# A change to a kernel

A Trainium2 kernel in raw Bass. Each change is traced through the code before it is run; then its result is given, and at the end why.

## The inputs

From the reference program:

~~~python
kernel_name = 'mk_flamingo_gated_d1_seqx_r4_1cbab5'
~~~

The reference program's inputs, by name, type and shape:

~~~text
x: float32 [2, 1024, 256]
ctx_1024: float32 [2, 64, 256]
g_xattn: float32 [1]
g_ffn: float32 [1]
L0_xattn_Wq: float32 [256, 1024]
L0_xattn_Wk: float32 [256, 1024]
L0_xattn_Wv: float32 [256, 1024]
L0_xattn_Wo: float32 [1024, 256]
L0_xattn_bo: float32 [256]
L0_ffn_gate_w: float32 [256, 8]
L0_ffn_w1: float32 [8, 256, 1024]
L0_ffn_b1: float32 [8, 1024]
L0_ffn_w2: float32 [8, 1024, 256]
L0_ffn_b2: float32 [8, 256]
~~~

## The kernel

This version passes the check below. Parts that the changes do not touch are left out, as marked.

~~~python
import concourse.bass as bass
from concourse import mybir
from contextlib import ExitStack
def gated_cross_attention_moe_kernel(nc, x, ctx_tokens, g_xattn, g_ffn, Wq, Wk, Wv, Wo, bo,
                                     gate_w, w1, b1, w2, b2, out):
    f32 = mybir.dt.float32
    f32r = mybir.dt.float32r
    u32 = mybir.dt.uint32
    i32 = mybir.dt.int32
    ALU = mybir.AluOpType
    ACT = mybir.ActivationFunctionType
    AX = mybir.AxisListType.X
    ds = bass.ds
    P = 128
    B, S, D = x.shape
    M = ctx_tokens.shape[1]
    HD = Wq.shape[1]
    DH = 64
    H = HD // DH
    E, _, F = w1.shape
    TOP = 2
    NT = B * S // P
    TB = S // P
    KD = D // P
    NP = HD // P
    NF = F // P
    HM = H * M
    CH = 512
    NCH = S // CH
    BANK = 512
    NQ = B * TOP
    SCALE = DH ** -0.5
    EPS = 1e-5
    LEAD, LAG = 2, 3
    assert 2 * DH == P and 2 * M == P and B * M == P and TOP == 2 and NCH == 2 and KD == 2
    x_rows = x.rearrange("b (p t) d -> p b t d", t=TB)
    out_rows = out.rearrange("(b p t) d -> p b t d", b=B, t=TB)
    cursor = [(nc.sbuf_base + 63) // 64 * 64]
    def place(name, shape, dtype=f32, at=None):
        size = 4
        for n in shape[1:]:
            size *= n
        offset = cursor[0] if at is None else at[0]
        t = nc.alloc_sbuf_tensor_at(name, shape, dtype, offset=offset)
        (cursor if at is None else at)[0] = offset + (size + 31) // 32 * 32
        return t
    xt = place("xt", [P, NT, D])
    ident = place("ident", [P, P])
# ... lines 49 to 76 left out
    share = place("share", [P, TOP])
    mix = place("mix", [P, TOP + 1, E])
    b1T = place("b1T", [P, E, NF])
    b2T = place("b2T", [P, E, KD])
    b1m = place("b1m", [P, TOP, NF, E])
    b2m = place("b2m", [P, KD, E])
    ones_row = place("ones_row", [1, P])
    iota = place("iota", [P, E])
    b1sel = place("b1sel", [P, B, TOP, NF])
    b2sel = place("b2sel", [P, B, KD])
    swt = place("swt", [P, NQ])
    bo_row = place("bo_row", [1, D])
    warm_w = place("warm_w", [P, P])
    warm = place("warm", [1, 2])
    cursor[0] = (cursor[0] + 63) // 64 * 64
    first = [cursor[0]]
    wq_sb = place("wq_sb", [P, KD, HD], at=first)
    wk_sb = place("wk_sb", [P, KD, HD], at=first)
    wv_sb = place("wv_sb", [P, KD, HD], at=first)
    wo_sb = place("wo_sb", [P, NP, D], at=first)
    wqT = place("wqT", [P, NP, D], at=first)
    kT_sb = place("kT_sb", [P, NP, B, M], at=first)
    vT_sb = place("vT_sb", [P, NP, B, M], at=first)
    ctx_sb = place("ctx_sb", [P, D], at=first)
    ctxT = place("ctxT", [P, KD, P], at=first)
    first2 = [cursor[0]]
    stage_w1 = [place("stage_w1_0", [P, KD, F], at=first2)]
    stage_w2 = [place("stage_w2_0", [P, NF, D], at=first2)]
    w1_hi = [place("w1_hi_0", [P, KD, F], f32r, at=first2)]
    w1_lo = [place("w1_lo_0", [P, KD, F], f32r, at=first2)]
    w2_hi = [place("w2_hi_0", [P, NF, D], f32r, at=first2)]
    w2_lo = [place("w2_lo_0", [P, NF, D], f32r, at=first2)]
    first3 = [first2[0]]
    oT = place("oT", [P, KD, S], at=first2)
# ... lines 111 to 130 left out
    w1_lo.append(place("w1_lo_1", [P, KD, F], f32r, at=second2))
    w2_hi.append(place("w2_hi_1", [P, NF, D], f32r, at=second2))
    w2_lo.append(place("w2_lo_1", [P, NF, D], f32r, at=second2))
    gel = place("gel", [P, 4, CH], at=sx_home)
    h_hi = place("h_hi", [P, 4, CH], f32r, at=second2)
    h_lo = place("h_lo", [P, 4, CH], f32r, at=third)
    assert second2[0] <= third[0] and third[0] <= second[0]
    def as_f32(ap):
        return ap.bitcast(f32)
    stack = ExitStack()
    with stack:
        ps = stack.enter_context(nc.psum_tensor("ps", [P, 8, BANK], f32))
        def sem(name):
            return stack.enter_context(nc.semaphore(name))
        ld_ctx, ld_wv, ld_wo = (sem("ld_" + n) for n in ("ctx", "wv", "wo"))
        ld_wq = [sem(f"ld_wq_{i}") for i in range(2)]
        ld_wk = [sem(f"ld_wk_{i}") for i in range(2)]
        ld_x = [sem(f"ld_x_{i}") for i in range(3)]
        ld_g, ld_bo, ld_gate, ld_b12 = sem("ld_g"), sem("ld_bo"), sem("ld_gate"), sem("ld_b12")
        ident_ready, zeros_ready, rows_ready = sem("ident_ready"), sem("zeros_ready"), sem("rows_ready")
        warm_ready, guess_ready = sem("warm_ready"), sem("guess_ready")
        tanh_done, tg_spread, tg_ready = sem("tanh_done"), sem("tg_spread"), sem("tg_ready")
        grp_done, grp_act, grp_dve = sem("grp_done"), sem("grp_act"), sem("grp_dve")
        grp_hi = sem("grp_hi")
        stats_done, ln_step, pool_step = sem("stats_done"), sem("ln_step"), sem("pool_step")
        ln_ready, xc_ready = sem("ln_ready"), sem("xc_ready")
        xn_ready, xT_done, xhi_ready, xlo_ready = (
            sem(n) for n in ("xn_ready", "xT_done", "xhi_ready", "xlo_ready"))
        scores_done, head_done, max_done, sub_done, exp_done, sum_done, recip_done, mul_done = (
            sem(n) for n in ("scores_done", "head_done", "max_done", "sub_done", "exp_done", "sum_done",
                             "recip_done", "mul_done"))
        pT_done, phi_ready, plo_ready, out_done, x1_done = (
            sem(n) for n in ("pT_done", "phi_ready", "plo_ready", "out_done", "x1_done"))
        y_ready, yT_done, yhi_ready, ylo_ready = (
            sem(n) for n in ("y_ready", "yT_done", "yhi_ready", "ylo_ready"))
        rep_ready, logits_done, idx_ready, gap_ready, gap_done, sel_ready = (
            sem(n) for n in ("rep_ready", "logits_done", "idx_ready", "gap_ready", "gap_done", "sel_ready"))
        y_rstd = sem("y_rstd")
        staged_w1 = [sem("staged_w1_0"), sem("staged_w1_1")]
        staged_half = [sem("staged_half_0"), sem("staged_half_1")]
        staged_w2 = [sem("staged_w2_0"), sem("staged_w2_1")]
        w_hi_done, w_lo_done = sem("w_hi_done"), sem("w_lo_done")
        h_done, gelu_done, hhi_ready, hlo_ready, w2_done = (
            sem(n) for n in ("h_done", "gelu_done", "hhi_ready", "hlo_ready", "w2_done"))
        FREE_BANKS, FREE_GELS, FREE_SPLITS = 2, 4, 4
        PIECES0 = 4
        Y1_AT = 4
        MEANS_AT, LOGITS_AT, SHARES_AT = Y1_AT + TB, Y1_AT + TB + 1, Y1_AT + TB + 2
        LOGITS = [2, 7]
        EARLY = {NT: (0, 1), NT + 1: (2,)}
        EARLY_BANK = [2, 3, 7]
        OWN_BANK = 5
        def behind(q, c):
            return 4 if q == 0 and c == 0 else 2
        def staged(q):
            return 16 * (q // TOP + q % TOP)
        PIECES = [0, 0, 0, 0, 2, 1, 1, 1, 1, 2, 2, 1, 2, 1, 2, 0]
        assert sum(PIECES) == len(PIECES) == NCH * NF
        def pieces(q, c, f):
            if q + 1 == NQ:
                return []
            if q > 0:
                return [(c, f)]
            n = c * NF + f
            return [(i // NF, i % NF) for i in range(sum(PIECES[:n]), sum(PIECES[:n + 1]))]
        FINISH_AT = (1, 1)
        def back_pair(c, f):
            return {(0, 1): 0, (0, 2): 1, (0, 3): 2, (0, 4): 3, (1, 3): 4, (1, 4): 5}.get((c, f))
        def sum_is_through(eng, b, c):
            eng.wait_ge(w2_done, ((b * TOP + TOP - 1) * NCH + c + 1) * NF + FREE_SPLITS)
            if b > 0:
                eng.wait_ge(oTT_done, (b - 1) * (TB // 2) + (c + 1) * (TB // 2 // NCH))
        def over_chunks(eng, q, body):
            if q in (0, NQ - 1):
                for c in range(NCH):
                    body(c)
            else:
                with eng.Fori(0, NCH) as c:
                    body(c)
        oT0_ready, oT1_ready, oTT_done, x2_done, stored = (
            sem(n) for n in ("oT0_ready", "oT1_ready", "oTT_done", "x2_done", "stored"))
        A0, V0 = [("A", i) for i in range(8)], [("vT", 0), ("vT", 1)] + [("VW", i) for i in range(4)]
        LATE = {5: ("VW", 4), 7: ("VW", 6)}
        late_groups = [(kind, i + odd) for kind, i in LATE.values() for odd in range(2)]
        setup_groups = [("ctxT", 0), ("kT", 0), ("kT", 1)] + [("wqT", i) for i in range(4)]
        groups = setup_groups + A0 + V0 + late_groups
        number = {g: n for n, g in enumerate(groups)}
        GRP_BANK = dict(zip(groups, [0, 1, 2, 3, 4, 5, 6, 0, 1, 2, 3, 4, 5, 6, 1, 2, 3, 4, 5, 0, 6] + [0, 1] * len(LATE)))
        assert all(s % 2 == 1 for s in LATE)
        GRP_BEFORE = {g: next((h for h in reversed(groups[:n]) if GRP_BANK[h] == GRP_BANK[g]), None)
                      for n, g in enumerate(groups)}
        ACT_READS = [("kT", 0), ("wqT", 0), ("wqT", 1), ("wqT", 2), ("vT", 0)]
        reader = {}
        counts = {"act": 0, "dve": 0}
        for kind, i in groups:
            who = "act" if (kind, i) in ACT_READS else "dve"
            counts[who] += 1
            reader[(kind, i)] = (who, counts[who])
        HI_AT = {g: n + 1 for n, g in enumerate(g for g in groups if g[0] in ("A", "VW"))}
        def a_part(w, i):
            half, ct, odd = i // 4, i // 2 % 2, i % 2
            return w[:, ct, :].rearrange("p (b u m x) -> p u m b x", b=B, u=4, x=M)[:, 2 * half + odd, :, :, :]
        def wait_group_read(eng, kind, i):
            who, n = reader[(kind, i)]
            eng.wait_ge(grp_act if who == "act" else grp_dve, n)
        STEPS = list(range(-LEAD, NT + LAG))
        Y_WITH_X = {8: 0, 9: 1, 10: 2, 11: 3, 12: 4, 13: 6}
        Y_AFTER = {12: 5, 13: 7}
        ROUTE0 = 14
        Y_PARTS = [(0, 4), (4, 8), (8, 12), (12, 16)]
        X_PARTS = [(0, TB // 2), (TB // 2, TB), (TB, NT)]
        def run_steps(step):
            for s in STEPS:
                step(s, s % 2)
        def active(t):
            return 0 <= t < NT
        def wait_pos(eng, s, v):
            if v > 0:
                eng.wait_ge(s, v)
        block = stack.enter_context(nc.Block())
        @block.sync
        def _(sp):
            def load_x(i, b, t0, t1):
                sp.dma_start(xt[:, b * TB + t0:b * TB + t1, :], x_rows[:, b, t0:t1, :]).then_inc(ld_x[i], 16)
            sp.dma_start(ctx_sb[:, :], ctx_tokens.rearrange("b m d -> (b m) d")).then_inc(ld_ctx, 16)
            sp.dma_start(wk_sb[:, :, 0:HD // 2], Wk.rearrange("(k p) n -> p k n", p=P)[:, :, 0:HD // 2]).then_inc(ld_wk[0], 16)
            load_x(0, 0, 0, TB // 2)
            for half in range(2):
                cols = slice(half * HD // 2, (half + 1) * HD // 2)
                sp.dma_start(wq_sb[:, :, cols], Wq.rearrange("(k p) n -> p k n", p=P)[:, :, cols]).then_inc(ld_wq[half], 16)
            sp.dma_start(wv_sb[:, :, :], Wv.rearrange("(k p) n -> p k n", p=P)).then_inc(ld_wv, 16)
            load_x(1, 0, TB // 2, TB)
            sp.dma_start(wo_sb[:, :, :], Wo.rearrange("(k p) n -> p k n", p=P)).then_inc(ld_wo, 16)
            load_x(2, 1, 0, TB)
            sp.dma_start(gate_sb[:, :, :], gate_w.rearrange("(k p) e -> p k e", p=P)).then_inc(ld_gate, 16)
            sp.dma_start(b1T[:, :, :], b1.rearrange("e (f p) -> p e f", p=P), allow_slow_non_contiguous=True).then_inc(ld_b12, 16)
            sp.dma_start(b2T[:, :, :], b2.rearrange("e (k p) -> p e k", p=P), allow_slow_non_contiguous=True).then_inc(ld_b12, 16)
            sp.wait_ge(grp_done, len(groups))
            for q in range(NQ):
                b, slot = q // TOP, q % TOP
                if q < TOP:
                    sp.wait_ge(*((x1_done, 1) if slot == 0 else (scores_done, NT)))
                else:
                    sp.wait_ge(w_lo_done, PIECES0 + 2 * NCH * NF * (q - TOP))
                sp.wait_ge(idx_ready, b + 1)
                e = sp.value_load(idx[0:1, b, slot:slot + 1], min_val=0, max_val=E - 1)
                w1_e = w1[ds(e, 1), :, :].rearrange("o (k p) n -> p (o k) n", p=P)
                if q == 0:
                    for half in range(2):
                        cols = slice(half * F // 2, (half + 1) * F // 2)
                        sp.dma_start(stage_w1[slot][:, :, cols], w1_e[:, :, cols]).then_inc(staged_half[half], 16)
                else:
                    sp.dma_start(stage_w1[slot][:, :, :], w1_e).then_inc(staged_w1[slot], 16)
                sp.dma_start(stage_w2[slot][:, :, :],
                             w2[ds(e, 1), :, :].rearrange("o (k p) n -> p (o k) n", p=P)).then_inc(staged_w2[slot], 16)
            for i in range(NT // 2):
                b, t = i * 2 // TB, i * 2 % TB
                sp.wait_ge(x2_done, i + 1)
                sp.dma_start(out_rows[:, b, t:t + 2, :], xt[:, i * 2:i * 2 + 2, :]).then_inc(stored, 16)
            sp.wait_ge(stored, 16 * (NT // 2))
        @block.gpsimd
        def _(pool):
            nc.gpsimd.memset(ident[:, :], 0.0).then_inc(zeros_ready, 1)
            pool.wait_ge(zeros_ready, 1)
            nc.gpsimd.affine_select(out=ident[:, :], in_=ident[:, :], compare_op=ALU.not_equal, fill=1.0,
                                    base=0, pattern=[[-1, P]], channel_multiplier=1).then_inc(ident_ready, 1)
            nc.gpsimd.memset(ones_row[:, :], 1.0).then_inc(rows_ready, 1)
            for e in range(E):
                last = nc.gpsimd.memset(iota[:, e:e + 1], float(e))
            last.then_inc(rows_ready, 1)
            pn = [0]
            def link(ins):
                pn[0] += 1
                ins.then_inc(pool_step, 1)
                pool.wait_ge(pool_step, pn[0])
            def newton(t0, t1, rstd, var, guess):
                r, n = rstd[:, t0:t1], t1 - t0
                v, u = ve_p[:, 0:n], nu_p[:, 0:n]
                tt, ts = nc.gpsimd.tensor_tensor, nc.gpsimd.tensor_scalar
                pool.wait_ge(guess_ready, guess)
                link(ts(v, var[:, t0:t1], -0.5, None, ALU.mult))
                for _ in range(3):
                    link(tt(u, v, r, ALU.mult))
                    link(tt(u, u, r, ALU.mult))
                    link(ts(u, u, 1.5, None, ALU.add))
                    link(tt(r, u, r, ALU.mult))
            def y_rstds(i):
                newton(*Y_PARTS[i], rstd2, ve_y, len(X_PARTS) + i + 1)
                pool.sem_inc(y_rstd, 1)
# ... lines 320 to 343 left out
            run_steps(step)
            pool.wait_ge(sel_ready, 1)
            for t in range(TB, NT):
                if t == Y_PARTS[3][0]:
# ... lines 348 to 355 left out
        def _(act):
# ... lines 357 to 360 left out
            def y_high(t, bank, c0, until):
                act.wait_ge(yT_done, until)
                for k in range(KD):
                    last = nc.scalar.activation(yT_hi[:, k, t * P:(t + 1) * P],
                                                ps[:, bank, c0 + k * P:c0 + (k + 1) * P],
                                                ACT.Copy, accum_out=ysum[:, k, t:t + 1])
                last.then_inc(yhi_ready, 1)
            def route(b):
                act.wait_ge(gap_ready, b + 1)
                nc.scalar.activation(gap[:, 1:2], gap[:, 0:1], ACT.Tanh, scale=0.5 / S).then_inc(gap_done, 1)
            def w1_high(half):
                cols = slice(half * F // 2, (half + 1) * F // 2)
                act.wait_ge(staged_half[half], 16)
                nc.scalar.activation(w1_hi[0][:, :, cols], stage_w1[0][:, :, cols], ACT.Copy).then_inc(w_hi_done, 1)
            def w2_high(half):
                rows = slice(half * NF // 2, (half + 1) * NF // 2)
                act.wait_ge(staged_w2[0], 16)
                act.wait_ge(sel_ready, 1)
                nc.scalar.activation(w2_hi[0][:, rows, :], stage_w2[0][:, rows, :], ACT.Copy,
                                     scale=swt[:, 0:1]).then_inc(w_hi_done, 1)
# ... lines 381 to 384 left out
            def group(kind, i):
                n = number[(kind, i)]
                bank = ps[:, GRP_BANK[(kind, i)], :]
                if kind in ("kT", "vT"):
                    act.wait_ge(grp_done, n + 1)
                    dst = kT_sb if kind == "kT" else vT_sb
                    nc.scalar.activation(dst[:, 4 * i:4 * i + 4, :, :].rearrange("p m b j -> p (m b j)"), bank, ACT.Copy,
                                         scale=SCALE if kind == "kT" else 1.0).then_inc(grp_act, 1)
                if kind == "wqT":
                    act.wait_ge(grp_done, n + 1)
# ... lines 395 to 405 left out
            def x_high(t):
                act.wait_ge(xT_done, t + 1)
                wait_pos(act, scores_done, t - 1)
                nc.scalar.activation(xT_hi[:, t % 2, :, :], ps[:, 7, 0:D].rearrange("p (k i) -> p k i", k=KD),
                                     ACT.Copy).then_inc(xhi_ready, 1)
# ... lines 411 to 419 left out
            def heads(t):
                par = t % 2
                act.wait_ge(max_done, t + 1)
                wait_pos(act, pT_done, 2 * (t - 1))
                for h in range(H // 2, H):
                    c0 = h * M
                    last = nc.scalar.activation(sx[:, par, c0:c0 + M], ps[:, 2 * par + 1, c0 - BANK:c0 - BANK + M],
                                                ACT.Exp, bias=mx[:, par, h:h + 1],
                                                accum_out=sm[:, par, h:h + 1])
                last.then_inc(head_done, 1)
# ... lines 430 to 471 left out
            run_steps(step)
            def finish(b, c):
                sum_is_through(act, b, c)
                nc.scalar.activation(oT[:, 0, c * CH:(c + 1) * CH], ps[:, 2 * c, :], ACT.Identity,
                                     bias=b2sel[:, b, 0:1]).then_inc(oT0_ready, 1)
            act.sem_inc(gelu_done, FREE_BANKS)
            for q in range(NQ):
# ... lines 479 to 482 left out
                if slot == TOP - 1 and b + 1 < B:
                    act.wait_ge(sel_ready, b + 2)
                def chunk(c):
                    for f in range(NF):
                        n = (c + q * NCH) * NF + f
                        act.wait_ge(h_done, n + 1)
                        act.wait_ge(hlo_ready, n + 1)
                        h_bank = EARLY_BANK[f] if q == 0 and c == 0 and f < 3 else 4 + f % 2
                        nc.scalar.activation(gel[:, f % 4, :], ps[:, h_bank, :], ACT.Gelu,
                                             bias=b1sel[:, b, slot, f:f + 1]).then_inc(gelu_done, 1)
                        if q == 0 and n == 2:
                            w2_high(1)
                        if q == 0 and n == SHARES_AT:
                            route(1)
                        for pc, pf in pieces(q, c, f):
                            nxt = 1 - slot
                            if pf == 0:
                                act.wait_ge(w2_done, q * NCH * NF + FREE_SPLITS)
                                act.wait_ge(staged_w1[nxt], staged(q + 1))
                                act.wait_ge(staged_w2[nxt], ((q + 1) // TOP + 1) * 16)
                            nc.scalar.activation(w1_hi[nxt][:, ds(pc, 1), pf * P:(pf + 1) * P],
                                                 stage_w1[nxt][:, ds(pc, 1), pf * P:(pf + 1) * P],
                                                 ACT.Copy).then_inc(w_hi_done, 1)
                            nc.scalar.activation(w2_hi[nxt][:, pf, ds(pc * P, P)], stage_w2[nxt][:, pf, ds(pc * P, P)],
                                                 ACT.Copy, scale=swt[:, q + 1:q + 2]).then_inc(w_hi_done, 1)
                        if q == 0:
                            if 0 <= n - Y1_AT < TB:
                                t = TB + n - Y1_AT
                                y_high(t, 6 + t % 2, 0, t + 1)
                        if q == NQ - 1 and (c, f) == FINISH_AT:
                            finish(B - 1, 0)
                over_chunks(act, q, chunk)
            finish(B - 1, 1)
        @block.vector
        def _(dve):
            ln = [0]
            def link(ins):
                ln[0] += 1
                ins.then_inc(ln_step, 1)
                dve.wait_ge(ln_step, ln[0])
            def norm(t0, t1, mean, rstd, var, parts=range(4)):
                tiles, n = slice(t0, t1), t1 - t0
                me, ce, mo, co = (stats1[:, tiles, i] for i in (1, 2, 4, 5))
                m, r = mean[:, tiles], rstd[:, tiles]
                v, d, u = var[:, tiles], dm[:, 0:n], nu[:, 0:n]
                tt, ts, stt = nc.vector.tensor_tensor, nc.vector.tensor_scalar, nc.vector.scalar_tensor_tensor
                if 0 in parts:
                    tt(d, me, mo, ALU.subtract)
                    tt(m, me, mo, ALU.add)
                    link(tt(v, ce, co, ALU.add))
                    ts(m, m, 0.5, None, ALU.mult)
                    tt(d, d, d, ALU.mult)
                    link(ts(v, v, 1.0 / D, EPS, ALU.mult, ALU.add))
                    link(stt(v, d, 0.25, v, ALU.mult, ALU.add))
                    link(ts(r.bitcast(i32), v.bitcast(i32), -0.5, float(0x5F3759DF), ALU.mult, ALU.add))
                for part in (1, 2, 3):
                    if part in parts:
                        link(stt(u, v, -0.5, r, ALU.mult, ALU.mult))
                        link(tt(u, u, r, ALU.mult))
                        link(stt(r, u, 1.5, r, ALU.add, ALU.mult))
            stats_at = [0]
            stats_of = {}
            def x_stats(i, tiles):
                dve.wait_ge(ld_x[i], 16)
                for t in tiles:
                    nc.vector.bn_stats(stats1[:, t, :], xt[:, t, :]).then_inc(stats_done, 1)
                    stats_at[0] += 1
                    stats_of[t] = stats_at[0]
            def x_norm(i):
                t0, t1 = X_PARTS[i]
                dve.wait_ge(stats_done, stats_of[t1 - 1])
                norm(t0, t1, mean1, rstd1, ve_x, (0,))
                dve.sem_inc(guess_ready, 1)
            def group(kind, i):
# ... lines 557 to 561 left out
                if kind == "kT":
                    dve.wait_ge(grp_done, n + 1)
                    nc.vector.tensor_scalar(kT_sb[:, 4 * i:4 * i + 4, :, :].rearrange("p m b j -> p (m b j)"), bank,
                                            SCALE, None, ALU.mult).then_inc(grp_dve, 1)
                if kind == "wqT":
                    dve.wait_ge(grp_done, n + 1)
# ... lines 568 to 584 left out
            def x_low(t):
                q = t % 2
                src = ps[:, 7, 0:D].rearrange("p (k i) -> p k i", k=KD)
                dve.wait_ge(xhi_ready, t + 1)
                nc.vector.tensor_tensor(xT_lo[:, q, :, :], src, as_f32(xT_hi[:, q, :, :]),
                                        ALU.subtract).then_inc(xlo_ready, 1)
# ... lines 591 to 606 left out
            def step(s, par):
# ... lines 608 to 624 left out
                if active(t):
                    q = (par - 1) % 2
                    dve.wait_ge(exp_done, t + 1)
                    nc.vector.tensor_reduce(sm[:, q, 0:H // 2], sx[:, q, 0:BANK].rearrange("p (h m) -> p h m", m=M),
                                            AX, ALU.add).then_inc(sum_done, 1)
                    dve.wait_ge(sum_done, t + 1)
                    dve.wait_ge(head_done, t + 1)
# ... lines 632 to 647 left out
                if active(t):
                    dve.wait_ge(scores_done, t + 1)
                    sc = ps[:, 2 * par:2 * par + 2, :].rearrange("p a (h m) -> p (a h) m", m=M)
                    nc.vector.tensor_reduce(mx[:, par, :], sc, AX, ALU.max, negate=True).then_inc(max_done, 1)
                if s in Y_AFTER:
                    y_low(Y_AFTER[s], 7, D, Y_AFTER[s] + 1)
                t = s
                if active(t):
                    dve.wait_ge(max_done, t + 1)
                    wait_pos(dve, pT_done, 2 * (t - 1))
                    nc.vector.tensor_tensor(sx[:, par, 0:BANK].rearrange("p (h m) -> p h m", m=M),
                                            sc[:, 0:H // 2, :],
                                            mx[:, par, 0:H // 2].unsqueeze(2).broadcast_to([P, H // 2, M]),
                                            ALU.add).then_inc(sub_done, 1)
                if s == 0:
                    group("vT", 1)
# ... lines 664 to 687 left out
            def residual(t):
                tile = xt[:, ds(t, 1), :].rearrange("p o d -> p (o d)")
                q = t % 2
                dve.wait_ge(out_done, t + 1)
                nc.vector.tensor_tensor(tile, ps[:, 6, q * D:(q + 1) * D], tile, ALU.add).then_inc(x1_done, 1)
            def residual_stats(t):
                dve.wait_ge(x1_done, t + 1)
                nc.vector.bn_stats(stats2[:, t, :], xt[:, t, :]).then_inc(stats_done, 1)
                stats_at[0] += 1
                stats_of[("x1", t)] = stats_at[0]
            def y_guess(i):
                t0, t1 = Y_PARTS[i]
                dve.wait_ge(stats_done, stats_of[("x1", t1 - 1)])
                norm(t0, t1, mean2, rstd2, ve_y, (0,))
                dve.sem_inc(guess_ready, 1)
            def y_tile(t):
                dve.wait_ge(y_rstd, t // 4 + 1)
                wait_pos(dve, yT_done, t - 1)
                nc.vector.tensor_scalar(yb[:, t % 2, :], xt[:, t, :], mean2[:, t:t + 1], rstd2[:, t:t + 1],
                                        ALU.subtract, ALU.mult).then_inc(y_ready, 1)
            def y_low(t, bank, c0, until):
                dve.wait_ge(yhi_ready, until)
                nc.vector.tensor_tensor(yT_lo[:, :, t * P:(t + 1) * P],
                                        ps[:, bank, c0:c0 + D].rearrange("p (k i) -> p k i", k=KD),
                                        as_f32(yT_hi[:, :, t * P:(t + 1) * P]), ALU.subtract).then_inc(ylo_ready, 1)
            def route_means(b):
                link(nc.vector.tensor_reduce(rep[:, :], ysum[:, :, b * TB:(b + 1) * TB], AX, ALU.add))
                nc.vector.tensor_copy(repb[:, :, :], rep[:, :].unsqueeze(2).broadcast_to([P, KD, P])).then_inc(rep_ready, 1)
            def route_pick(b):
                dve.wait_ge(logits_done, b + 1)
                link(nc.vector.tensor_copy(lg[:, :], ps[:, LOGITS[b], D:D + E]))
                link(nc.vector.max(top[:, :], lg[:, :]))
                nc.vector.max_index(idx[:, b, :], top[:, :], lg[:, :]).then_inc(idx_ready, 1)
                nc.vector.tensor_tensor(gap[:, 0:1], top[:, 0:1], top[:, 1:2], ALU.subtract).then_inc(gap_ready, 1)
                dve.wait_ge(idx_ready, b + 1)
                link(nc.vector.tensor_copy(idxf[:, :], idx[:, b, 0:TOP]))
                nc.vector.tensor_tensor(hot[:, :, :], iota[:, :].unsqueeze(1).broadcast_to([P, TOP, E]),
                                        idxf[:, :].unsqueeze(2).broadcast_to([P, TOP, E]), ALU.is_equal)
# ... lines 726 to 743 left out
            def w1_low(half):
                cols = slice(half * F // 2, (half + 1) * F // 2)
                dve.wait_ge(w_hi_done, half + 1)
                nc.vector.tensor_tensor(w1_lo[0][:, :, cols], stage_w1[0][:, :, cols],
                                        as_f32(w1_hi[0][:, :, cols]), ALU.subtract).then_inc(w_lo_done, 1)
            def w2_low(half):
                rows = slice(half * NF // 2, (half + 1) * NF // 2)
                dve.wait_ge(w_hi_done, 2 + half + 1)
                nc.vector.scalar_tensor_tensor(w2_lo[0][:, rows, :], stage_w2[0][:, rows, :], swt[:, 0:1],
                                               as_f32(w2_hi[0][:, rows, :]), ALU.mult,
                                               ALU.subtract).then_inc(w_lo_done, 1)
            run_steps(step)
            def along_expert_0(n):
                if n == 2:
                    w2_low(1)
                if n == 3:
                    y_guess(3)
                if 0 <= n - Y1_AT < TB:
                    t = TB + n - Y1_AT
                    y_low(t, 6 + t % 2, 0, t + 1)
                if n == MEANS_AT:
                    route_means(1)
                if n == LOGITS_AT:
                    route_pick(1)
                if n == SHARES_AT:
                    route_shares(1)
            def second_residual(pair):
                tiles = xt[:, 2 * pair:2 * pair + 2, :]
                dve.wait_ge(oTT_done, pair + 1)
                nc.vector.tensor_tensor(tiles, ps[:, 6 + pair % 2, :].rearrange("p (t d) -> p t d", t=2), tiles,
                                        ALU.add).then_inc(x2_done, 1)
            def finish(b, c):
                sum_is_through(dve, b, c)
                nc.vector.tensor_scalar(oT[:, 1, c * CH:(c + 1) * CH], ps[:, 2 * c + 1, :], b2sel[:, b, 1:2],
                                        None, ALU.add).then_inc(oT1_ready, 1)
            for q in range(NQ):
                b, slot = q // TOP, q % TOP
                if slot == 0 and b > 0:
                    for c in range(NCH):
                        finish(b - 1, c)
                def chunk(c):
                    for f in range(NF):
                        n = (c + q * NCH) * NF + f
                        dve.wait_ge(gelu_done, n + 1 + FREE_BANKS)
                        dve.wait_ge(w2_done, n + 1)
                        nc.vector.tensor_copy(h_hi[:, f % 4, :], gel[:, f % 4, :]).then_inc(hhi_ready, 1)
                        dve.wait_ge(hhi_ready, n + 1)
                        nc.vector.tensor_tensor(h_lo[:, f % 4, :], gel[:, f % 4, :], as_f32(h_hi[:, f % 4, :]),
                                                ALU.subtract).then_inc(hlo_ready, 1)
                        for pc, pf in pieces(q, c, f):
                            nxt, i = 1 - slot, (pc + q * NCH) * NF + pf
                            dve.wait_ge(w_hi_done, PIECES0 + i * 2 + 1)
                            nc.vector.tensor_tensor(w1_lo[nxt][:, ds(pc, 1), pf * P:(pf + 1) * P],
                                                    stage_w1[nxt][:, ds(pc, 1), pf * P:(pf + 1) * P],
                                                    as_f32(w1_hi[nxt][:, ds(pc, 1), pf * P:(pf + 1) * P]),
                                                    ALU.subtract).then_inc(w_lo_done, 1)
                            dve.wait_ge(w_hi_done, PIECES0 + i * 2 + 2)
                            nc.vector.scalar_tensor_tensor(w2_lo[nxt][:, pf, ds(pc * P, P)],
                                                           stage_w2[nxt][:, pf, ds(pc * P, P)], swt[:, q + 1:q + 2],
                                                           as_f32(w2_hi[nxt][:, pf, ds(pc * P, P)]), ALU.mult,
                                                           ALU.subtract).then_inc(w_lo_done, 1)
                        if q == 0:
                            along_expert_0(n)
                        if q == NQ - 1:
                            if (c, f) == FINISH_AT:
                                finish(B - 1, 0)
                            if back_pair(c, f) is not None:
                                second_residual(back_pair(c, f))
                over_chunks(dve, q, chunk)
            finish(B - 1, 1)
            for pair in range(NT // 2 - 2, NT // 2):
                second_residual(pair)
        @block.tensor
        def _(pe):
            mm = nc.tensor.matmul
            pe.wait_ge(warm_ready, 1)
            def warm_up(n):
                for _ in range(n):
                    mm(ps[:, 7, 0:P], warm_w[:, :], warm_w[:, :], start=True, stop=True)
            def three(acc, hi_w, lo_w, hi_x, lo_x, start, stop):
                mm(acc, hi_w, hi_x, start=start, stop=False)
                mm(acc, hi_w, lo_x, start=False, stop=False)
                return mm(acc, lo_w, hi_x, start=False, stop=stop)
            def group(kind, i):
                n = number[(kind, i)]
# ... lines 829 to 831 left out
                if kind == "ctxT":
                    pe.wait_ge(ident_ready, 1)
                    pe.wait_ge(ld_ctx, 16)
                    for k in range(KD):
                        last = nc.tensor.transpose(bank[:, k * P:(k + 1) * P], ctx_sb[:, k * P:(k + 1) * P], ident[:, :])
                if kind in ("kT", "vT"):
                    w_sb = wk_sb if kind == "kT" else wv_sb
                    pe.wait_ge(ld_wk[i] if kind == "kT" else ld_wv, 16)
                    wait_group_read(pe, "ctxT", 0)
                    for m in range(4):
# ... lines 842 to 853 left out
            def two_banks(kind, i):
                banks = []
                for odd in range(2):
                    banks.append(ps[:, GRP_BANK[(kind, i + odd)], :])
                    if GRP_BEFORE[(kind, i + odd)]:
                        wait_group_read(pe, *GRP_BEFORE[(kind, i + odd)])
                return banks
# ... lines 861 to 898 left out
            pe.wait_ge(tanh_done, 1)
            mm(ps[:, 7, 0:2], ones_row[:, :], tg_row[:, :], start=True, stop=True).then_inc(tg_spread, 1)
            for i in range(4):
                group("wqT", i)
# ... lines 903 to 990 left out
            def y_transpose(t, bank, c0):
                pe.wait_ge(y_ready, t + 1)
                for k in range(KD):
                    last = nc.tensor.transpose(ps[:, bank, c0 + k * P:c0 + (k + 1) * P],
                                               yb[:, t % 2, k * P:(k + 1) * P], ident[:, :])
                last.then_inc(yT_done, 1)
            def route(b):
                pe.wait_ge(rep_ready, b + 1)
                pe.wait_ge(ylo_ready, (b + 1) * TB)
                pe.wait_ge(ld_gate, 16)
                for k in range(KD):
                    last = mm(ps[:, LOGITS[b], D:D + E], repb[:, k, :], gate_sb[:, k, :], start=(k == 0), stop=(k == KD - 1))
                last.then_inc(logits_done, 1)
            def first_layer(q, c, f):
                slot, n = q % TOP, (c + q * NCH) * NF + f
                tok = (c + q // TOP * NCH) * CH
                first = q == 0 and c == 0
                h_bank = EARLY_BANK[f] if first and f < 3 else 4 + f % 2
                if not (first and f < OWN_BANK):
                    pe.wait_ge(gelu_done, n + 1)
                for k in range(KD):
                    hi, lo = (w[slot][:, k, f * P:(f + 1) * P] for w in (w1_hi, w1_lo))
                    last = three(ps[:, h_bank, :], hi, lo, yT_hi[:, k, ds(tok, CH)], yT_lo[:, k, ds(tok, CH)],
                                 k == 0, k == KD - 1)
                last.then_inc(h_done, 1)
            run_steps(step)
            pe.wait_ge(plo_ready, 2 * NT)
            pe.sem_inc(w2_done, FREE_SPLITS)
            def second_layer(q, c, f):
                slot, n = q % TOP, (c + q * NCH) * NF + f
                if f == 0 and q >= TOP:
                    pe.wait_ge(oT0_ready, q // TOP * NCH)
                    pe.wait_ge(oT1_ready, q // TOP * NCH)
                pe.wait_ge(hlo_ready, n + 1 + FREE_GELS)
                for d in range(KD):
                    hi, lo = (w[slot][:, f, d * P:(d + 1) * P] for w in (w2_hi, w2_lo))
                    acc = ps[:, ds(c * KD + d, 1), :].rearrange("p o n -> p (o n)")
                    last = three(acc, hi, lo, h_hi[:, f % 4, :], h_lo[:, f % 4, :],
                                 slot == 0 and f == 0, slot == TOP - 1 and f == NF - 1)
                last.then_inc(w2_done, 1)
            def back(pair):
                c = pair // (CH // P // 2)
                pe.wait_ge(oT0_ready, c + 1)
                pe.wait_ge(oT1_ready, c + 1)
                if pair >= 2:
                    pe.wait_ge(x2_done, pair - 1)
                for j in range(2 * KD):
                    t0 = (2 * pair + j // KD) * P % S
                    last = nc.tensor.transpose(ps[:, 6 + pair % 2, j * P:(j + 1) * P],
                                               oT[:, j % KD, t0:t0 + P], ident[:, :])
                last.then_inc(oTT_done, 1)
            def along_expert_0(n):
                if 0 <= n - Y1_AT < TB:
                    t = TB + n - Y1_AT
                    if t == TB:
                        pe.wait_ge(x1_done, NT)
                    if t == TB + 1:
                        pe.wait_ge(gelu_done, FREE_BANKS + 3)
                    pe.wait_ge(ylo_ready, max(TB, t - 1))
                    y_transpose(t, 6 + t % 2, 0)
                if n == LOGITS_AT:
                    route(1)
            for q in range(NQ):
                b, slot = q // TOP, q % TOP
                def chunk(c):
                    if q > 0:
                        pe.wait_ge(w_lo_done, q * (2 * NCH * NF) + PIECES0)
                    for f in range(NF):
                        lag = behind(q, c)
                        if q == 0 and c == 0:
                            if f < 3:
                                continue
                            if f == NF // 2:
                                pe.wait_ge(w_lo_done, 2)
                        first_layer(q, c, f)
                        if q == 0:
                            along_expert_0(c * NF + f)
                        if q == NQ - 1 and back_pair(c, f) is not None:
                            back(back_pair(c, f))
                        if q == 0 and c == 0 and f == lag:
                            pe.wait_ge(w_lo_done, 3)
                        if f >= lag:
                            second_layer(q, c, f - lag)
                    for f in range(NF - behind(q, c), NF):
                        if q == 0 and c == 0 and f == NF // 2:
                            pe.wait_ge(w_lo_done, PIECES0)
                        second_layer(q, c, f)
                over_chunks(pe, q, chunk)
            for pair in range(NT // 2 - 2, NT // 2):
                back(pair)
_INS = ["x", "ctx_1024", "g_xattn", "g_ffn", "L0_xattn_Wq", "L0_xattn_Wk", "L0_xattn_Wv", "L0_xattn_Wo",
        "L0_xattn_bo", "L0_ffn_gate_w", "L0_ffn_w1", "L0_ffn_b1", "L0_ffn_w2", "L0_ffn_b2"]
def kernel(**inputs):
    import numpy as _np
    import concourse.bacc as _bacc
    from concourse import mybir as _mybir
    from concourse.bass_utils import run_bass_kernel_spmd as _run
    nc = _bacc.Bacc("TRN2", target_bir_lowering=False, num_devices=1)
    arrays, args = {}, []
    for name in _INS:
        a = _np.ascontiguousarray(inputs[name])
        arrays[f"in_{name}_dram"] = a
        args.append(nc.dram_tensor(f"in_{name}_dram", a.shape, _mybir.dt.from_np(a.dtype), kind="ExternalInput").ap())
    shape = inputs["x"].shape
    out = nc.dram_tensor("out_0_dram", (shape[0] * shape[1], shape[2]), _mybir.dt.float32,
                         kind="ExternalOutput").ap()
    gated_cross_attention_moe_kernel(nc, *args, out)
    r = _run(nc, [arrays], core_ids=[0])
    return r.results[0]["out_0_dram"].reshape(shape)
~~~

## The check

Each version is built for the chip and then run in the instruction-level simulator with its race detector on. The run must end, and the outputs must be finite and agree with the reference within bounds. A version can fail by a data race, a semaphore race, a deadlock, NaN or inf, wrong values, a read of memory that it has not written, or a refusal by the build. The simulator fills memory that was never written with NaN and refuses most reads of bytes that still belong to an earlier tile.

## Change 1, to the kernel above

~~~diff
--- before.py
+++ after.py
@@ -88,6 +88,8 @@
     bo_row = place("bo_row", [1, D])
     warm_w = place("warm_w", [P, P])
     warm = place("warm", [1, 2])
+    b2_rows = place("b2_rows", [E, D])
+    mixT = place("mixT", [E, P])
     cursor[0] = (cursor[0] + 63) // 64 * 64
     first = [cursor[0]]
     wq_sb = place("wq_sb", [P, KD, HD], at=first)
@@ -147,6 +149,9 @@
         ld_wk = [sem(f"ld_wk_{i}") for i in range(2)]
         ld_x = [sem(f"ld_x_{i}") for i in range(3)]
         ld_g, ld_bo, ld_gate, ld_b12 = sem("ld_g"), sem("ld_bo"), sem("ld_gate"), sem("ld_b12")
+        ld_b2 = sem("ld_b2")
+        mixT_done, mixT_ready, b2_done, b2_added = (sem(n) for n in ("mixT_done", "mixT_ready", "b2_done", "b2_added"))
+        tile_done, tile_ready = sem("tile_done"), sem("tile_ready")
         ident_ready, zeros_ready, rows_ready = sem("ident_ready"), sem("zeros_ready"), sem("rows_ready")
         warm_ready, guess_ready = sem("warm_ready"), sem("guess_ready")
         tanh_done, tg_spread, tg_ready = sem("tanh_done"), sem("tg_spread"), sem("tg_ready")
@@ -193,15 +198,23 @@
                 return [(c, f)]
             n = c * NF + f
             return [(i // NF, i % NF) for i in range(sum(PIECES[:n]), sum(PIECES[:n + 1]))]
+        T_END = NT - CH // P
+        TILE_BANK = [2, 3, 6, 7]
+        B2_MIX_AT, B2_ROW_AT, B2_BANK = 6, 7, 7
+        def by_tokens(q, c):
+            return q >= TOP and c == NCH - 1
         FINISH_AT = (1, 1)
-        def back_pair(c, f):
-            return {(0, 1): 0, (0, 2): 1, (0, 3): 2, (0, 4): 3, (1, 3): 4, (1, 4): 5}.get((c, f))
+        def back_pair(q, c, f):
+            return {(TOP, 0, 1): 0, (TOP, 0, 2): 1, (TOP, 0, 3): 2, (TOP, 0, 4): 3,
+                    (NQ - 1, 1, 3): 4, (NQ - 1, 1, 4): 5}.get((q, c, f))
+        def back_bank(pair):
+            return 6 + pair % 2 if pair < TB // 2 else pair - TB // 2
         def sum_is_through(eng, b, c):
             eng.wait_ge(w2_done, ((b * TOP + TOP - 1) * NCH + c + 1) * NF + FREE_SPLITS)
             if b > 0:
                 eng.wait_ge(oTT_done, (b - 1) * (TB // 2) + (c + 1) * (TB // 2 // NCH))
         def over_chunks(eng, q, body):
-            if q in (0, NQ - 1):
+            if q != 1:
                 for c in range(NCH):
                     body(c)
             else:
@@ -265,6 +278,7 @@
             sp.dma_start(gate_sb[:, :, :], gate_w.rearrange("(k p) e -> p k e", p=P)).then_inc(ld_gate, 16)
             sp.dma_start(b1T[:, :, :], b1.rearrange("e (f p) -> p e f", p=P), allow_slow_non_contiguous=True).then_inc(ld_b12, 16)
             sp.dma_start(b2T[:, :, :], b2.rearrange("e (k p) -> p e k", p=P), allow_slow_non_contiguous=True).then_inc(ld_b12, 16)
+            sp.dma_start(b2_rows[:, :], b2[:, :]).then_inc(ld_b2, 16)
             sp.wait_ge(grp_done, len(groups))
             for q in range(NQ):
                 b, slot = q // TOP, q % TOP
@@ -283,11 +297,14 @@
                     sp.dma_start(stage_w1[slot][:, :, :], w1_e).then_inc(staged_w1[slot], 16)
                 sp.dma_start(stage_w2[slot][:, :, :],
                              w2[ds(e, 1), :, :].rearrange("o (k p) n -> p (o k) n", p=P)).then_inc(staged_w2[slot], 16)
-            for i in range(NT // 2):
+            for i in range(T_END // 2):
                 b, t = i * 2 // TB, i * 2 % TB
                 sp.wait_ge(x2_done, i + 1)
                 sp.dma_start(out_rows[:, b, t:t + 2, :], xt[:, i * 2:i * 2 + 2, :]).then_inc(stored, 16)
-            sp.wait_ge(stored, 16 * (NT // 2))
+            for t in range(T_END, NT):
+                sp.wait_ge(tile_ready, t - T_END + 1)
+                sp.dma_start(out_rows[:, B - 1, t - TB:t - TB + 1, :], xt[:, t:t + 1, :]).then_inc(stored, 16)
+            sp.wait_ge(stored, 16 * (T_END // 2 + NT - T_END))
         @block.gpsimd
         def _(pool):
             nc.gpsimd.memset(ident[:, :], 0.0).then_inc(zeros_ready, 1)
@@ -512,7 +529,6 @@
                         if q == NQ - 1 and (c, f) == FINISH_AT:
                             finish(B - 1, 0)
                 over_chunks(act, q, chunk)
-            finish(B - 1, 1)
         @block.vector
         def _(dve):
             ln = [0]
@@ -770,8 +786,17 @@
             def second_residual(pair):
                 tiles = xt[:, 2 * pair:2 * pair + 2, :]
                 dve.wait_ge(oTT_done, pair + 1)
-                nc.vector.tensor_tensor(tiles, ps[:, 6 + pair % 2, :].rearrange("p (t d) -> p t d", t=2), tiles,
+                nc.vector.tensor_tensor(tiles, ps[:, back_bank(pair), :].rearrange("p (t d) -> p t d", t=2), tiles,
                                         ALU.add).then_inc(x2_done, 1)
+            def b2_row(n):
+                if n == B2_MIX_AT:
+                    dve.wait_ge(mixT_done, 1)
+                    nc.vector.tensor_copy(mixT[:, :], ps[0:E, B2_BANK, 0:P]).then_inc(mixT_ready, 1)
+                if n == B2_ROW_AT:
+                    dve.wait_ge(b2_done, 1)
+                    tiles = xt[:, T_END:NT, :]
+                    row = ps[:, B2_BANK, D:2 * D].unsqueeze(1).broadcast_to([P, NT - T_END, D])
+                    nc.vector.tensor_tensor(tiles, row, tiles, ALU.add).then_inc(b2_added, 1)
             def finish(b, c):
                 sum_is_through(dve, b, c)
                 nc.vector.tensor_scalar(oT[:, 1, c * CH:(c + 1) * CH], ps[:, 2 * c + 1, :], b2sel[:, b, 1:2],
@@ -804,15 +829,19 @@
                                                            ALU.subtract).then_inc(w_lo_done, 1)
                         if q == 0:
                             along_expert_0(n)
-                        if q == NQ - 1:
-                            if (c, f) == FINISH_AT:
-                                finish(B - 1, 0)
-                            if back_pair(c, f) is not None:
-                                second_residual(back_pair(c, f))
+                        if q == TOP and c == 0:
+                            b2_row(f)
+                        if q == NQ - 1 and (c, f) == FINISH_AT:
+                            finish(B - 1, 0)
+                        if q >= TOP and back_pair(q, c, f) is not None:
+                            second_residual(back_pair(q, c, f))
                 over_chunks(dve, q, chunk)
-            finish(B - 1, 1)
-            for pair in range(NT // 2 - 2, NT // 2):
-                second_residual(pair)
+            dve.wait_ge(b2_added, 1)
+            for t in range(T_END, NT):
+                j = t - T_END
+                dve.wait_ge(tile_done, j + 1)
+                nc.vector.tensor_tensor(xt[:, t, :], ps[:, TILE_BANK[j], 0:D], xt[:, t, :],
+                                        ALU.add).then_inc(tile_ready, 1)
         @block.tensor
         def _(pe):
             mm = nc.tensor.matmul
@@ -1016,12 +1045,45 @@
             run_steps(step)
             pe.wait_ge(plo_ready, 2 * NT)
             pe.sem_inc(w2_done, FREE_SPLITS)
+            def token_tile(q, f, j):
+                slot, acc = q % TOP, ps[:, TILE_BANK[j], 0:D]
+                toks = slice(j * P, (j + 1) * P)
+                return three(acc, h_hi[:, f % 4, toks], h_lo[:, f % 4, toks], w2_hi[slot][:, f, :], w2_lo[slot][:, f, :],
+                             slot == 0 and f == 0, slot == TOP - 1 and f == NF - 1)
+            def last_tiles():
+                half = CH // P // 2
+                n = (NCH * NQ - 1) * NF
+                pe.wait_ge(hlo_ready, n + NF - 1 + FREE_GELS)
+                for j in range(half):
+                    token_tile(NQ - 1, NF - 2, j)
+                pe.wait_ge(hlo_ready, n + NF + FREE_GELS)
+                for j in range(2 * half):
+                    if j >= half:
+                        token_tile(NQ - 1, NF - 2, j)
+                    token_tile(NQ - 1, NF - 1, j).then_inc(tile_done, 1)
+            def b2_row(n):
+                if n == B2_MIX_AT:
+                    pe.wait_ge(sel_ready, B)
+                    pe.wait_ge(x2_done, TB // 2)
+                    nc.tensor.transpose(ps[0:E, B2_BANK, 0:P], mix[:, TOP, :], ident[:, :]).then_inc(mixT_done, 1)
+                if n == B2_ROW_AT:
+                    pe.wait_ge(ld_b2, 16)
+                    pe.wait_ge(mixT_ready, 1)
+                    mm(ps[:, B2_BANK, D:2 * D], mixT[:, :], b2_rows[:, :], start=True, stop=True).then_inc(b2_done, 1)
             def second_layer(q, c, f):
                 slot, n = q % TOP, (c + q * NCH) * NF + f
                 if f == 0 and q >= TOP:
                     pe.wait_ge(oT0_ready, q // TOP * NCH)
                     pe.wait_ge(oT1_ready, q // TOP * NCH)
                 pe.wait_ge(hlo_ready, n + 1 + FREE_GELS)
+                if by_tokens(q, c):
+                    if f == 0:
+                        pe.wait_ge(x2_done, TB // 2)
+                        pe.wait_ge(b2_added, 1)
+                    for j in range(CH // P):
+                        last = token_tile(q, f, j)
+                    last.then_inc(w2_done, 1)
+                    return
                 for d in range(KD):
                     hi, lo = (w[slot][:, f, d * P:(d + 1) * P] for w in (w2_hi, w2_lo))
                     acc = ps[:, ds(c * KD + d, 1), :].rearrange("p o n -> p (o n)")
@@ -1036,7 +1098,7 @@
                     pe.wait_ge(x2_done, pair - 1)
                 for j in range(2 * KD):
                     t0 = (2 * pair + j // KD) * P % S
-                    last = nc.tensor.transpose(ps[:, 6 + pair % 2, j * P:(j + 1) * P],
+                    last = nc.tensor.transpose(ps[:, back_bank(pair), j * P:(j + 1) * P],
                                                oT[:, j % KD, t0:t0 + P], ident[:, :])
                 last.then_inc(oTT_done, 1)
             def along_expert_0(n):
@@ -1065,8 +1127,10 @@
                         first_layer(q, c, f)
                         if q == 0:
                             along_expert_0(c * NF + f)
-                        if q == NQ - 1 and back_pair(c, f) is not None:
-                            back(back_pair(c, f))
+                        if q == TOP and c == 0:
+                            b2_row(f)
+                        if q >= TOP and back_pair(q, c, f) is not None:
+                            back(back_pair(q, c, f))
                         if q == 0 and c == 0 and f == lag:
                             pe.wait_ge(w_lo_done, 3)
                         if f >= lag:
@@ -1074,10 +1138,10 @@
                     for f in range(NF - behind(q, c), NF):
                         if q == 0 and c == 0 and f == NF // 2:
                             pe.wait_ge(w_lo_done, PIECES0)
-                        second_layer(q, c, f)
+                        if q < NQ - 1 or c < NCH - 1:
+                            second_layer(q, c, f)
                 over_chunks(pe, q, chunk)
-            for pair in range(NT // 2 - 2, NT // 2):
-                back(pair)
+            last_tiles()
 _INS = ["x", "ctx_1024", "g_xattn", "g_ffn", "L0_xattn_Wq", "L0_xattn_Wk", "L0_xattn_Wv", "L0_xattn_Wo",
         "L0_xattn_bo", "L0_ffn_gate_w", "L0_ffn_w1", "L0_ffn_b1", "L0_ffn_w2", "L0_ffn_b2"]
 def kernel(**inputs):
~~~

### Trace

1. Hunks in order.
   - SBUF: `b2_rows` [E, D] and `mixT` [E, P] are placed before `first`.
   - Seven semaphores: `ld_b2`, `mixT_done`, `mixT_ready`, `b2_done`, `b2_added`, `tile_done`, `tile_ready`.
   - Constants: `T_END`, `TILE_BANK` [2,3,6,7], `B2_BANK` 7. `back_pair` takes q, `back_bank` is new, and `over_chunks` loops dynamically only for q=1.
   - SP: DMA of `b2_rows`; pair stores for 6 pairs, then 4 tile stores.
   - ACT: last `finish(B - 1, 1)` removed.
   - DVE: `back_bank`, `b2_row`, pairs 0..3 moved to q=2, tail replaced by four tile adds.
   - PE: `token_tile`, `last_tiles`, `b2_row`, a token branch in `second_layer`, back pairs moved, tail changed.

2. Sizes. B=2, NCH=2, CH=512 give S=1024, TB=8, NT=16. KD=2 gives D=256. `PIECES` has 16 entries, so NF=8. NQ=4. `T_END`=12. Chunk 1 of batch 1 starts at column (1+2)*512=1536, which is tile 12, so tile j of the chunk is xt tile 12+j.

3. Orientation of `token_tile`. Stationary `h_hi[:, f % 4, toks]` is [128, 128] and moving `w2_hi[slot][:, f, :]` is [128, 256]; the result is [token, D] in `ps[:, TILE_BANK[j], 0:D]`. The Trainium skill's TensorE page defines the product as `lhsT.T @ rhs`. The three products are h_hi·w_hi, h_hi·w_lo and h_lo·w_hi, matching the old split. All operands are f32r and N=256 lies within one bank. The layout equals xt's, so no transpose back is needed.

4. Accumulation. Start is at slot 0, f=0 (q=2); stop is at slot 1, f=7 (q=3). Does another start clear a tile's bits in between? After q=2 chunk 1 begins, banks 2, 3, 6 and 7 are written by nothing else: first layers use 4 and 5, chunk 0 of q=3 uses 0 and 1, and pairs 4 and 5 use `pair - TB // 2` = 0 and 1. Each bank carries one group, so the bank-wide clear is harmless.

5. First token write (q=2, c=1, f=0). Banks 2 and 3 were last read by `finish(0, 1)`, ACT on 2 and DVE on 3; `oT0_ready` and `oT1_ready` >= 2 cover them. Banks 6 and 7 held pairs 0..3; `x2_done` >= 4 covers their reads. The bias row in bank 7 is covered by `b2_added` >= 1. Closed.

6. Moved pairs at q=2. `finish(0, c)` on DVE precedes its q=2 chunk loop, waiting `w2_done` 28 and 36; the full 32 second layers plus 4 make 36. The ACT counterpart lies in a left-out part; the printed counts are consistent with it running at the same place. PE f=1 runs back(0), f=2 back(1), f=3 back(2) after `x2_done` 1, f=4 back(3) after 2. DVE f=1 adds pair 0 after `oTT_done` 1. For DVE to reach f=4 it needs gelu 4 and `w2_done` 37, meaning second layer (2,0,0), which PE issues at f=2. No cycle.

7. Are banks 6 and 7 free for back(0) so early? Their last users were the q=0 y transposes and the logits of batch 1. `y_low` waits `yhi_ready` and so follows ACT's reads, `route_pick` is on DVE, and both precede the DVE `finish` in its FIFO. back(0) waits `oT1_ready`. Ordered.

8. `b2_row`. PE f=6: wait `sel_ready` 2, wait `x2_done` 4 (given at DVE f=4), transpose mix row into `ps[0:E, 7, 0:P]`. DVE f=6 needs h(6), issued by PE just before, and `w2_done` 39, i.e. second layer (2,0,2), issued at PE f=4; then it copies and raises `mixT_ready`. PE f=7 issues h(7), waits `ld_b2` 16 and `mixT_ready`, and multiplies [E,128] by [E,256] into 7, D:2D. DVE f=7 waits `b2_done` and adds it to xt tiles 12..15. The start of this matmul comes after mixT was copied out. PE's next works go to banks 0, 1, 4 and 5, so no bank is shared during the reads.

9. Operand legality and values there. The transpose output is `in.T @ identity` = [E, 128], fp32. The copy and row add each have one PSUM input, as a VectorE instruction may. Nothing printed writes `mix` after batch 1. `route_shares` is left out, so that `mix[:, TOP, :]` holds the gated sum of both shares is read only from its shape, the [P, KD, E] `b2m`, and the name. That batch 1's value is in place follows from `sel_ready` 2, which ACT also uses for batch 1's swt.

10. Early writes to xt 12..15 at q=2: is an old reader possible? The y values for these tiles passed through `y_ready`, transpose, `yhi_ready` and `y_low` on DVE during q=0, before this instruction. Stores wait for `tile_ready`. Closed. The tail waits `b2_added` before reading the same tiles again.

11. Chunk 1, q=3. `finish(B - 1, 0)` at (1,1) waits 7*8+4=60; second layers through (3,0,7) are 56, plus 4 is 60, and PE's tail for c=0 still emits them since c < 1. It also waits `oTT_done` 2, so oT columns 0..511 were read by pairs 0 and 1. back(4) at f=3 waits `oT0_ready`, `oT1_ready` >= 3, so banks 0 and 1 have been read before being overwritten. Columns are (8*128)%1024=0 for pair 4 and 256 for pair 5: correct.

12. Missing `w2_done` increments in `last_tiles`: who needs them? The greatest DVE wait is n+1=64 at n=63. Second layers done by then with (3,1,0..3) are 60, plus 4 is 64, and (3,1,3) is issued at PE f=5. PE reaches f=7, gelu follows, no stall. The wait for 68 belonged to the removed `finish(B - 1, 1)`, gone from both ACT and DVE.

13. `last_tiles`. n=(8-1)*8=56; the first wait is 67, equal to the old f=6 wait 62+1+4; the second is 68. Sequence: f6 j0, f6 j1, f7 j0, f7 j1, f6 j2, f7 j2, f6 j3, f7 j3. Every j gets f6 once and f7 once, in that order, and `tile_done` reaches 4. h slots 2 and 3 are not overwritten afterwards. DVE reads bank 2 at `tile_done` 1 while PE writes 3, 6, 7. No shared bank.

14. Stores. SP waits `x2_done` 1..6; DVE gives 4 at q=2 and 2 at q=3. Then tiles 12..15 go to rows 4..7 of batch 1. The total is 16*(6+4)=160 and ten DMAs are issued. Staging of experts precedes these, so its order is unchanged.

15. Fori for q=1. `by_tokens`, `back_pair`, the `b2_row` guards and the tail condition all test q first, so the register c is never compared by Python. At q=2 plain ints go into `ds(pc, 1)`, as at q=0. Closed.

16. Space. Growth is 1024+512=1536 bytes per partition, a multiple of 64, before the overlay bases. The total cannot be formed because placements are left out; growth is small. Semaphores reach about 84 of the 256 on the core, of which some are reserved.

17. Weighing. No wait lacks its increment, no bank has two engines on it, and the counts agree. The riskiest new access is the token tiles' first write to bank 7, closed by `pe.wait_ge(b2_added, 1)`, and to bank 6, closed by `pe.wait_ge(x2_done, TB // 2)`. What remains open is the unseen contents of `mix`. The forecast is a pass.

Verdict before the run: it passes the check (chance of passing: 87 in 100).

### Result

The version passed the check. It also gave the right result on a Trainium2 chip.

## Why change 1 passed

A near version failed with a data race:

~~~text
PsumBankConflict: PSUM bank conflict (core 0): DVE READ(ps) and the earlier PE WRITE(ps) both use PSUM bank 7, partitions 0-31, and nothing orders them: the earlier instruction is PE instruction #1353 and engine DVE is only synchronized with PE instructions through #1340.
Prior Instruction I-4481 :  PE Matmult wait:S[sel_ready]>=2 out=[dt.float32@ps_set+3584:[[4096, 8], [1, 128]]] in=[dt.float32@ident_50_set:[[128, 128], [1, 128]], dt.float32@mix_79_set+16:[[24, 128], [1, 8]]] start_tensor_calc=True stop_tensor_calc=True is_transpose=True tile_size=(128, 32) tile_position=(0, 0)  update:S[mixT_done]++1
[cut]
~~~

From that version to this one:

~~~diff
--- before.py
+++ after.py
@@ -201,5 +201,5 @@
         T_END = NT - CH // P
         TILE_BANK = [2, 3, 6, 7]
-        B2_MIX_AT, B2_ROW_AT, B2_BANK = 5, 6, 7
+        B2_MIX_AT, B2_ROW_AT, B2_BANK = 6, 7, 7
         def by_tokens(q, c):
             return q >= TOP and c == NCH - 1
@@ -1065,4 +1065,5 @@
                 if n == B2_MIX_AT:
                     pe.wait_ge(sel_ready, B)
+                    pe.wait_ge(x2_done, TB // 2)
                     nc.tensor.transpose(ps[0:E, B2_BANK, 0:P], mix[:, TOP, :], ident[:, :]).then_inc(mixT_done, 1)
                 if n == B2_ROW_AT:
~~~

The riskiest spot is the reuse of bank 7 at q=2. `back(3)` fills it at f=4, and DVE's `second_residual(3)` reads it at its own f=4. PE's last wait on `x2_done` up to that point, `pe.wait_ge(x2_done, pair - 1)` with pair 3, asks only for 2, so it does not cover the read of pair 3.

`b2_row` then transposes `mix` into `ps[0:E, B2_BANK, 0:P]`, the same bank. `pe.wait_ge(x2_done, TB // 2)` asks for 4, and pair 3's add posts that value on completion, so the write comes after the read.

The near version issued the transpose at f=5 with only `pe.wait_ge(sel_ready, B)`, an event of the routing. The message names exactly that Matmult (`S[sel_ready]>=2`, `ps_set+3584`, `S[mixT_done]++1`) and a DVE read of bank 7. That the read is `second_residual(3)` is likely, since the message does not name it. Moving the step from 5 to 6 gives no ordering by itself; the added wait does.

The rule comes from the message, and the Trainium skill's PSUM page agrees: two engines on one bank and quadrant must be ordered. Here the transpose would also overwrite columns still to be added. The later bias product into bank 7 waits for `mixT_ready`, and the token tiles wait for `b2_added`.

The trace in hindsight. The forecast was right. Step 8 decided it: it places `x2_done` 4 before the transpose and gives DVE f=4 as its source, though it does not spell out that `back(3)` alone waits only for 2. Steps 5, 12 and 13 close the other risks, with recounted waits of 64, 67 and 68. Step 17 names the token tiles' first write as riskiest; the near run broke at the earlier transpose. Step 9 rested on the left-out `route_shares` for the contents of `mix[:, TOP, :]`, and step 6 on a left-out place for ACT's `finish`; the passing result settles both for the simulator, and the correct chip run agrees.

To carry over. To carry over: when a new PE write reuses a PSUM bank that another engine drains, check that PE waits for a count that can be posted only after the last drain of that bank has completed, such as that drain's own count or that of a later compute instruction of the draining engine; the wait made for an earlier buffer in the rotation, or a later place in the loop, does not give that order.
